# A change to a kernel

A Trainium2 kernel in raw Bass. Each change is traced through the code before it is run; then its result is given, and at the end why.

## The kernel

This version passes the check below. Parts that the changes do not touch are left out, as marked.

~~~python
import numpy as np
from contextlib import ExitStack
import concourse.bass as bass
from concourse import mybir
F32 = mybir.dt.float32
BF16 = mybir.dt.bfloat16
FP16 = mybir.dt.float16
U32 = mybir.dt.uint32
I32 = mybir.dt.int32
ALU = mybir.AluOpType
ACT = mybir.ActivationFunctionType
AX = mybir.AxisListType
P = 128
B, T, D = 4, 512, 256
TOK = B * T
NT = TOK // P
TPB = T // P
# ... lines 18 to 21 left out
QK = H0 * HD + HKV * HD
# ... lines 23 to 33 left out
NE, TOPK, NG, TOPG = 64, 8, 8, 4
# ... lines 35 to 38 left out
NBLK = (TOK * TOPK + NE * P) // P
BPN = 48
assert NBLK == TPB * BPN
NLOAD = NBLK + 4
ROW = D + NE
SCRATCH = {
    "qk_parts": ((B, NP_ * 2 + 2, P, T), BF16),
    "rows": ((TOK + P, ROW), F32),
    "y8": ((TOK * TOPK + NLOAD * P, D), F32),
# ... lines 48 to 50 left out
def sbuf(ctx, nc, name, shape, dt=F32):
    return ctx.enter_context(nc.sbuf_tensor(name, shape, dt))
def psum(ctx, nc, name, shape, dt=F32):
    return ctx.enter_context(nc.psum_tensor(name, shape, dt))
def sems(ctx, nc, *names):
    return [ctx.enter_context(nc.semaphore(n)) for n in names]
def prime(eng, *semaphores):
    for s in semaphores:
        eng.sem_inc(s, 1)
def apart(eng, sem):
    eng.sem_inc(sem, 1)
class Chain:
    def __init__(self, eng, sem):
        self.eng, self.sem, self.base, self.n = eng, sem, 0, 0
    def did(self, ins):
        ins.then_inc(self.sem, 1)
        self.n += 1
    def last(self):
        self.eng.wait_ge(self.sem, self.base + self.n)
    def step(self, ins):
        self.did(ins)
        self.last()
# ... lines 73 to 78 left out
def layer0_dense(nc, t, x_sb, v_pad):
    ctx = ExitStack()
    with ctx:
# ... lines 82 to 97 left out
        mv = sbuf(ctx, nc, "a_mv", [P, NT, 2])
        var = sbuf(ctx, nc, "a_var", [P, NT])
        std = sbuf(ctx, nc, "a_std", [P, NT])
        rstd = sbuf(ctx, nc, "a_rstd", [P, NT])
        xn = sbuf(ctx, nc, "a_xn", [P, TPB, D])
# ... lines 103 to 106 left out
        rest = sbuf(ctx, nc, "a_rest", [P, QK])
# ... lines 108 to 116 left out
        (const_in, had_in, wgu_in, wd_in, wqkv_in, scale_in, dve_step, pool_step, had_ready, had_copied,
         down_had, down_copied, var_ready, std_ready, xn_ready, xT_ready, xT_copied,
         qkv_ready, qkv_copied, parts_ready, partsT_ready, partsT_copied, stored, gu_ready,
         silu_ready, h_ready, down_ready, added, w_ready, v_clear) = sems(
            ctx, nc, *("a_" + s for s in (
                "const_in had_in wgu_in wd_in wqkv_in scale_in dve_step pool_step had_ready had_copied "
                "down_had down_copied var_ready std_ready xn_ready xT_ready xT_copied "
# ... lines 124 to 126 left out
        block = ctx.enter_context(nc.Block())
        @block.sync
        def _(sp):
            prime(sp, stored)
            sp.dma_start(had[:, :, :], t["had"]).then_inc(had_in, 16)
            for m, name in enumerate(("w_gateT", "w_upT")):
                sp.dma_start(w_raw[:, :, m, :],
                             t[name].rearrange("(k p) i -> p k i", p=P)).then_inc(wgu_in, 16)
            sp.dma_start(wd_raw[:, :, :], t["w_downT"].rearrange("(j p) d -> p j d", p=P))\
              .then_inc(wd_in, 16)
            with sp.Fori(0, B) as n:
                sp.wait_ge(partsT_copied, 1 + (n + 1) * TPB)
                sp.dma_start(t["qk_parts"][bass.ds(n, 1)].rearrange("b m p s -> p (b m) s"),
                             stage[:, :, :]).then_inc(stored, 16)
            sp.wait_ge(stored, 1 + B * 16)
        @block.gpsimd
        def _(pool):
            pool.memset(v_pad[:, :, :, :], 0.0).then_inc(v_clear, 1)
            pool.wait_ge(v_clear, 1)
            pool.memset(v_pad[:, :, :, HD:HD + 1], 1.0).then_inc(v_clear, 1)
            ch = Chain(pool, pool_step)
            pool.wait_ge(down_copied, 1)
            src, dst = wd_a, wd_b
            for h in (1, 2, 4):
                a = src[:, :, :].rearrange("p (u r h) d -> p u r (h d)", r=2, h=h)
                o = dst[:, :, :].rearrange("p (u r h) d -> p u r (h d)", r=2, h=h)
                ch.did(nc.gpsimd.tensor_tensor(o[:, :, 0, :], a[:, :, 0, :], a[:, :, 1, :], ALU.add))
                ch.step(nc.gpsimd.tensor_tensor(o[:, :, 1, :], a[:, :, 0, :], a[:, :, 1, :], ALU.subtract))
                src, dst = dst, src
            pool.wait_ge(scale_in, 64)
            for j in range(NI0):
                ch.did(nc.gpsimd.tensor_scalar(dst[:, j, :], src[:, j, :], su_dp[:, j:j + 1], None,
                                               ALU.mult))
            ch.last()
            scale = ws_dp[:, :].rearrange("p (a d) -> p a d", a=1).to_broadcast([P, NI0, D])
            nc.gpsimd.tensor_tensor(w_down[:, :, :], dst[:, :, :], scale, ALU.mult).then_inc(w_ready, 1)
        @block.scalar
        def _(act):
# ... lines 165 to 172 left out
            for b in range(B):
                act.dma_start(x_sb[:, TPB * b:TPB * (b + 1), :],
                              t["x"][T * b:T * (b + 1), :].rearrange("(i p) d -> p i d", p=P))\
                   .then_inc(x_in[b], 16)
            act.dma_start(ident[:, :], t["ident"]).then_inc(const_in, 16)
            act.dma_start(identb[:, :], t["identb"]).then_inc(const_in, 16)
            act.dma_start(rope[:, :, :, :], t["rope"]).then_inc(const_in, 16)
# ... lines 180 to 183 left out
            for m in range(KD):
                for w in range(2):
                    for c in range(2):
                        s = (m * 2 + w) * 2 + c
                        act.wait_ge(had_ready, s + 1)
                        nc.scalar.activation(w_gu[:, m, w, c * 512:(c + 1) * 512], ps_gu[:, s % 4, :],
                                             ACT.Copy, scale=su_ug[:, m:m + 1]).then_inc(had_copied, 1)
# ... lines 191 to 196 left out
            with act.Fori(0, B) as n:
# ... lines 198 to 215 left out
                for i in range(NI0):
# ... lines 217 to 221 left out
                    nc.scalar.activation(sg[:, i % 2, :], ps_gu[:, 2 * (i % 2), :], ACT.Silu,
                                         scale=ws_ug[:, 1, i:i + 1]).then_inc(silu_ready, 1)
# ... lines 224 to 227 left out
        @block.vector
        def _(dve):
            prime(dve, parts_ready, h_ready, added)
            ch = Chain(dve, dve_step)
            for i in range(NT):
                if i % TPB == 0:
                    dve.wait_ge(x_in[i // TPB], 16)
                ch.did(nc.vector.bn_stats(stats[:, i, :], x_sb[:, i, :]))
            ch.last()
            for i in range(NT):
                ch.did(nc.vector.bn_aggr(mv[:, i, :], stats[:, i, :]))
            ch.last()
            nc.vector.tensor_scalar(var[:, :], mv[:, :, 1], EPS, None, ALU.add).then_inc(var_ready, 1)
            dve.wait_ge(std_ready, 1)
            ch.step(nc.vector.reciprocal(rstd[:, :], std[:, :]))
            dve.wait_ge(const_in, 48)
            PER = TPB * 10
            with dve.Fori(0, B) as n:
                ch.enter(n, PER)
                dve.wait_ge(xT_ready, 1 + n * TPB)
                for i in range(TPB):
                    xi = x_sb[:, bass.ds(n * TPB + i, 1), :].rearrange("p a d -> p (a d)")
                    nc.vector.tensor_scalar(
                        xn[:, i, :], xi, mv[:, bass.ds(n * TPB + i, 1), 0:1].rearrange("p a b -> p (a b)"),
                        rstd[:, bass.ds(n * TPB + i, 1)], ALU.subtract, ALU.mult).then_inc(xn_ready, 1)
                def rotate(i):
# ... lines 254 to 259 left out
                    ch.did(nc.vector.tensor_tensor(rot[:, :].rearrange("p (h c) -> p h c", c=HD),
                                                   q3, cos, ALU.mult))
                    for r in range(2):
                        ch.did(nc.vector.tensor_tensor(
                            b4[:, :, :, r], q4[:, :, :, 1 - r],
                            sin[:, :, :, r].to_broadcast([P, QK // HD, HD // 2]), ALU.mult))
                    ch.last()
# ... lines 267 to 273 left out
                    ch.did(nc.vector.tensor_copy(pq[:, 0, :], rot[:, 0:nq]))
                    ch.step(nc.vector.tensor_copy(pk[:, 0, :], rot[:, nq:]))
                    ch.did(nc.vector.tensor_tensor(rest[:, 0:nq], rot[:, 0:nq], pq[:, 0, :], ALU.subtract))
                    ch.step(nc.vector.tensor_tensor(rest[:, nq:], rot[:, nq:], pk[:, 0, :], ALU.subtract))
                    ch.did(nc.vector.tensor_copy(pq[:, 1, :], rest[:, 0:nq]))
                    ch.step(nc.vector.tensor_copy(pk[:, 1, :], rest[:, nq:]))
                    nc.vector.tensor_tensor(pq[:, 2, :], rest[:, 0:nq], pq[:, 1, :], ALU.subtract)\
                      .then_inc(parts_ready, 1)
                    nc.vector.tensor_tensor(pk[:, 2, :], rest[:, nq:], pk[:, 1, :], ALU.subtract)\
                      .then_inc(parts_ready, 1)
                def gate(i):
# ... lines 285 to 287 left out
                    nc.vector.scalar_tensor_tensor(hT[:, i, :], ps_gu[:, 2 * (i % 2) + 1, :],
                                                   ws_ug[:, 0, i:i + 1], sg[:, i % 2, :],
                                                   ALU.mult, ALU.mult).then_inc(h_ready, 1)
# ... lines 291 to 298 left out
                for i in range(TPB):
                    xi = x_sb[:, bass.ds(n * TPB + i, 1), :].rearrange("p a d -> p (a d)")
# ... lines 301 to 304 left out
        @block.tensor
        def _(pe):
# ... lines 307 to 327 left out
            pe.wait_ge(const_in, 48)
            pe.wait_ge(wqkv_in, 48)
            with pe.Fori(0, B) as n:
                pe.wait_ge(added, 1 + n * TPB)
                for i in range(TPB):
                    pe.wait_ge(xn_ready, n * TPB + i + 1)
                    if i >= 2:
                        pe.wait_ge(xT_copied, n * TPB + i - 1)
                    for k in range(KD):
                        ins = nc.tensor.transpose(ps_x[:, i % 2, k * P:(k + 1) * P],
                                                  xn[:, i, k * P:(k + 1) * P], ident[:, :])
# ... lines 339 to 380 left out
def layer0_attention(nc, t, v_pad, yn):
    ctx = ExitStack()
    with ctx:
# ... lines 384 to 402 left out
        (const_in, mask_in, waits, step, max_ready, max_done, max_kept, heads_done, mT_ready, m_split, m_in,
         st_ready, exp_done, pv_done, y_copied, yT_ready, norm_done) = sems(
            ctx, nc, *("b_" + s for s in (
                "const_in mask_in waits step max_ready max_done max_kept heads_done mT_ready m_split m_in "
# ... lines 407 to 409 left out
        block = ctx.enter_context(nc.Block())
# ... lines 411 to 414 left out
        @block.sync
        def _(sp):
# ... lines 417 to 452 left out
            sp.dma_start(ident[:, :], t["ident"]).then_inc(const_in, 16)
            sp.dma_start(identb[:, :], t["identb"]).then_inc(const_in, 16)
            sp.dma_start(causal[:, :], t["causal"]).then_inc(const_in, 16)
# ... lines 456 to 464 left out
        @block.scalar
        def _(act):
            prime(act, exp_done, y_copied)
            for b in range(B):
                with act.Fori(0, REP) as h:
                    hi = h + b * REP
                    def copy_y(G):
                        act.wait_ge(pv_done, 1 + hi * 2 + G + 1)
                        act.wait_ge(yT_ready, 1 + hi * 2)
                        nc.scalar.activation(y_raw[:, G, :], ps_y[:, :], ACT.Copy).then_inc(y_copied, 1)
                    act.wait_ge(pv_done, 1 + hi * 2)
                    for g in range(HKV):
                        gi = hi * HKV + g
                        for u in range(3):
                            act.wait_ge(st_ready, gi * 3 + u + 1)
                            n = UCOL[u + 1] - UCOL[u]
                            nc.scalar.activation(probs[:, g, UCOL[u]:UCOL[u + 1]], ps_e[:, u, 0:n],
                                                 ACT.Exp, scale=SCALE0).then_inc(exp_done, 1)
                        if g == 6:
                            copy_y(0)
                    copy_y(1)
        @block.vector
        def _(dve):
            prime(dve, norm_done, max_done, max_kept)
            dve.wait_ge(mask_in, 16)
            for ph in range(B + 1):
                with dve.Fori(0, REP) as h:
                    hi = h + (ph - 1) * REP if ph else h
                    def normalize(G):
# ... lines 494 to 501 left out
                        nc.vector.tensor_tensor(o, y[:, :, :, 0:HD],
                                                rden[:, :, :].rearrange("p a (j c) -> p a j c", c=1)
                                                .to_broadcast([P, TPB, 4, HD]),
                                                ALU.mult).then_inc(norm_done, 1)
# ... lines 506 to 533 left out
                if ph < B:
                    dve.wait_ge(mT_ready, ph + 1)
                    base = ph * 2
                    nc.vector.tensor_scalar(negmaxT[:, :], ps_t[:, 0, :], -1.0, None, ALU.mult)\
# ... lines 538 to 543 left out
                    nc.vector.tensor_tensor(m_rest[:, :], negmaxT[:, :], m_parts[:, 0, :],
                                            ALU.subtract).then_inc(heads_done, 1)
# ... lines 546 to 548 left out
                    nc.vector.tensor_tensor(m_parts[:, 2, :], m_rest[:, :], m_parts[:, 1, :],
                                            ALU.subtract).then_inc(m_split, 1)
        @block.tensor
        def _(pe):
            prime(pe, pv_done, yT_ready)
            for ph in range(B + 1):
# ... lines 555 to 629 left out
                if ph < B:
                    pe.wait_ge(max_kept, 1 + (ph + 1) * REP)
                    if ph == 0:
                        pe.wait_ge(const_in, 48)
# ... lines 634 to 637 left out
def layer1_front(nc, t, x_sb, yn, xT, logits):
    ctx = ExitStack()
    with ctx:
# ... lines 641 to 644 left out
        xn = sbuf(ctx, nc, "c_xn", [P, NT, D])
        stats = sbuf(ctx, nc, "c_stats", [P, NT, 6])
        mv = sbuf(ctx, nc, "c_mv", [P, NT, 2])
        var = sbuf(ctx, nc, "c_var", [P, NT])
        std = sbuf(ctx, nc, "c_std", [P, NT])
        rstd = sbuf(ctx, nc, "c_rstd", [P, NT])
# ... lines 651 to 654 left out
        (w_in, step, yT_ready, yT_copied, o_ready, x_added, var_ready, std_ready, rstd_ready, xn_ready,
         xn_stored, xT_ready, xT_copied, r_ready, r_copied) = sems(
            ctx, nc, *("c_" + s for s in (
                "w_in step yT_ready yT_copied o_ready x_added var_ready std_ready rstd_ready xn_ready "
                "xn_stored xT_ready xT_copied r_ready r_copied").split()))
        block = ctx.enter_context(nc.Block())
        @block.sync
        def _(sp):
            sp.dma_start(ident[:, :], t["ident"]).then_inc(w_in, 16)
            for w, name in ((w_o, "woT"), (w_r, "routerT")):
                sp.dma_start(w[:, :, :], t[name].rearrange("(k p) i -> p k i", p=P)).then_inc(w_in, 16)
            for n in range(NT):
# ... lines 667 to 678 stand in the diff
                act.wait_ge(yT_ready, n + 1)
                if n >= 2:
                    act.wait_ge(o_ready, n - 1)
                nc.scalar.activation(yT[:, n % 2, :], ps_yT[:, n % 2, 0:D], ACT.Copy).then_inc(yT_copied, 1)
            def root(b):
                act.wait_ge(var_ready, b + 1)
                nc.scalar.activation(std[:, b * TPB:(b + 1) * TPB], var[:, b * TPB:(b + 1) * TPB],
                                     ACT.Sqrt).then_inc(std_ready, 1)
            def copy_xT(n):
                act.wait_ge(xT_ready, n + 1)
                nc.scalar.activation(xT[:, n, :], ps_xT[:, n % 2, 0:D], ACT.Copy).then_inc(xT_copied, 1)
            def copy_r(n):
                act.wait_ge(r_ready, n + 1)
                nc.scalar.activation(logits[:, n, :], ps_r[:, n % 2, 0:NE], ACT.Copy).then_inc(r_copied, 1)
            for n in range(TPB):
                copy_yT(n)
            root(0)
            for b in range(B):
                for n in range(b * TPB, (b + 1) * TPB):
                    if n + TPB < NT:
                        copy_yT(n + TPB)
                    copy_xT(n)
                    if n:
                        copy_r(n - 1)
                if b + 1 < B:
                    root(b + 1)
            copy_r(NT - 1)
        @block.vector
        def _(dve):
            ch = Chain(dve, step)
            V = nc.vector
            for b in range(B):
                tiles = range(b * TPB, (b + 1) * TPB)
                for n in tiles:
                    dve.wait_ge(o_ready, n + 1)
                    V.tensor_tensor(x_sb[:, n, :], x_sb[:, n, :], ps_o[:, n % 2, 0:D], ALU.add)\
                     .then_inc(x_added, 1)
                    if n > b * TPB:
                        dve.wait_ge(x_added, n)
                        ch.did(V.bn_stats(stats[:, n - 1, :], x_sb[:, n - 1, :]))
                n = (b + 1) * TPB - 1
                dve.wait_ge(x_added, n + 1)
                ch.step(V.bn_stats(stats[:, n, :], x_sb[:, n, :]))
                for n in tiles:
                    ch.did(V.bn_aggr(mv[:, n, :], stats[:, n, :]))
                ch.last()
                s = slice(b * TPB, (b + 1) * TPB)
# ... lines 726 to 731 stand in the diff
            def transpose_y(n):
                if n >= 2:
                    pe.wait_ge(yT_copied, n - 1)
                for k in range(KD):
                    ins = nc.tensor.transpose(ps_yT[:, n % 2, k * P:(k + 1) * P],
                                              yn[:, n, k * P:(k + 1) * P], ident[:, :])
# ... lines 738 to 746 left out
            def transpose_x(n):
                pe.wait_ge(xn_ready, n + 1)
                if n >= 2:
                    pe.wait_ge(xT_copied, n - 1)
                for k in range(KD):
                    ins = nc.tensor.transpose(ps_xT[:, n % 2, k * P:(k + 1) * P],
                                              xn[:, n, k * P:(k + 1) * P], ident[:, :])
# ... lines 754 to 768 left out
                    if n + TPB + 1 < NT:
                        transpose_y(n + TPB + 1)
                    output(n + TPB)
                transpose_x(n)
                if n:
                    router(n - 1)
            router(NT - 1)
# ... lines 776 to 787 stand in the diff
        zeros = sbuf(ctx, nc, "d_zeros", [P, ROW])
        val = sbuf(ctx, nc, "d_val", [P, NT, NE])
        v8 = sbuf(ctx, nc, "d_v8", [P, NT, 8])
        w = sbuf(ctx, nc, "d_w", [P, NT, NE])
        is_pad = sbuf(ctx, nc, "d_is_pad", [P, NLOAD])
        code = sbuf(ctx, nc, "d_code", [P, NLOAD])
        token = sbuf(ctx, nc, "d_token", [P, NLOAD], I32)
        rank = sbuf(ctx, nc, "d_rank", [P, NLOAD], I32)
        row = sbuf(ctx, nc, "d_row", [P, NLOAD])
        pad_row = sbuf(ctx, nc, "d_pad_row", [P, NLOAD])
# ... lines 798 to 805 left out
        gs = sbuf(ctx, nc, "d_gs", [P, NT, NG])
        gm = sbuf(ctx, nc, "d_gm", [P, NT, NG])
        m8 = sbuf(ctx, nc, "d_m8", [P, NT, 8])
        sel = sbuf(ctx, nc, "d_sel", [P, NT, NE])
        selb = sbuf(ctx, nc, "d_selb", [P, NT, NE], BF16)
        wsum = sbuf(ctx, nc, "d_wsum", [P, NT])
        nb = sbuf(ctx, nc, "d_nb", [P, 3, NE])
# ... lines 813 to 818 stand in the diff
        oh_b = sbuf(ctx, nc, "d_oh_b", [P, NOH, NLOAD], FP16)
        ps_cum = psum(ctx, nc, "d_ps_cum", [P, 2, 512])
# ... lines 821 to 842 stand in the diff
            sp.dma_start(w_qkv[:, :, :], t["w_qkv1T"].rearrange("(k p) i -> p k i", p=P)).then_inc(wqkv_in, 16)
# ... lines 844 to 850 stand in the diff
            sp.wait_ge(zeroed, 1)
            sp.dma_start(t["rows"][TOK:TOK + P, :], zeros[:, :]).then_inc(cleared, 16)
            sp.wait_ge(w_ready, 1)
            sp.dma_start(t["rows"][0:TOK, D:ROW].rearrange("(n p) e -> p n e", p=P), w[:, :, :])\
              .then_inc(w_out, 16)
            sp.wait_ge(be_ready, 1)
            sp.dma_start(t["blocks"].rearrange("(c p) -> p c", p=P), be_i[:, :],
                         allow_slow_non_contiguous=True).then_inc(be_out, 16)
            sp.dma_start(t["blocks_f"].rearrange("(c p) -> p c", p=P), be[:, :],
                         allow_slow_non_contiguous=True).then_inc(be_out, 16)
            sp.wait_ge(be_out, 32)
            sp.dma_start(block_expert[:, :], t["blocks"].rearrange("(a c) -> a c", a=1))\
              .then_inc(be_in, 16)
            sp.dma_start(expert_f[:, :], t["blocks_f"].partition_broadcast(P)).then_inc(be_in, 16)
            sp.wait_ge(be_in, 32)
            sp.wait_ge(w_out, 16)
            sp.wait_ge(cleared, 16)
# ... lines 868 to 884 stand in the diff
            V = nc.vector
            def tt(out, a, b, op):
                ch.step(V.tensor_tensor(out, a, b, op))
            dve.wait_ge(bias_in, 16)
            dve.wait_ge(sig_done, 1)
            bc = bias[:, :].rearrange("p (a e) -> p a e", a=1).to_broadcast([P, NT, NE])
            tt(s4[:, :, :], sc[:, :, :], bc, ALU.add)
# ... lines 892 to 903 left out
            dve.wait_ge(const_in, 6 * 16)
            gg = [P, NT * NG, NG]
            mine = gs[:, :, :].rearrange("p n (g a) -> p (n g) a", a=1).to_broadcast(gg)
            for i in range(NT):
# ... lines 908 to 911 left out
                ch.did(V.tensor_tensor(a, others, mine[:, sl], ALU.is_ge))
                ch.did(V.tensor_tensor(b, others, mine[:, sl], ALU.is_gt))
            ch.last()
            for x, y in ((ta, 0), (tb, 1)):
                x4 = x[:, :].rearrange("p (n g) -> p n g", g=NG * NG)
                o = order[:, y:y + 1].rearrange("p a g h -> p a (g h)").to_broadcast([P, NT, NG * NG])
                tt(x4, x4, o, ALU.mult)
# ... lines 919 to 923 left out
            tt(ta[:, :].rearrange("p (x c) -> p x c", c=EPG), v,
               gm[:, :, :].rearrange("p n (g a) -> p (n g) a", a=1).to_broadcast([P, NT * NG, EPG]),
               ALU.mult)
            ch.step(V.tensor_scalar(ta[:, :], ta[:, :], 0.0, None, ALU.add))
            rep = tb[:, :].rearrange("p (n e) -> p n e", e=NE)
            for i in range(NT):
                ch.did(V.max(m8[:, i, :], tmp[:, i, :]))
            ch.last()
            for i in range(NT):
                ch.did(V.match_replace(rep[:, i, :], m8[:, i, :], tmp[:, i, :], -3e38))
            ch.last()
            tt(sel[:, :, :], tmp, rep, ALU.not_equal)
            V.tensor_copy(selb[:, :, :], sel[:, :, :]).then_inc(sel_ready, 1)
            tt(w[:, :, :], sc[:, :, :], sel[:, :, :], ALU.mult)
# ... lines 938 to 940 left out
            ch.step(V.tensor_scalar(wsum[:, :], wsum[:, :], RSCALE, None, ALU.mult))
            V.tensor_tensor(w[:, :, :], w[:, :, :],
                            wsum[:, :].rearrange("p (n a) -> p n a", a=1).to_broadcast([P, NT, NE]),
                            ALU.mult).then_inc(w_ready, 1)
            ch.did(V.tensor_scalar(pad_row[:, :], iota[:, :], float(P), pad_id[:, 1:2], ALU.mult, ALU.add))
            dve.wait_ge(cum_ready, 1)
            ch.step(V.tensor_scalar(nb[:, 0, :], ps_tot[:, 0:NE], (P - 1) / 2, 1.0 / P, ALU.add, ALU.mult))
# ... lines 948 to 950 left out
            for k in range(6):
                a, b = nb[:, src, :], nb[:, 1 + k % 2, :]
                ch.did(V.tensor_copy(b[:, 0:1 << k], a[:, 0:1 << k]))
# ... lines 954 to 956 left out
            ch.did(V.tensor_copy(last[0:1, :], incl[0:1, :]))
# ... lines 958 to 962 left out
            V.tensor_copy(be_i[:, :], be[:, :]).then_inc(be_ready, 1)
            tt(base, incl, nb[:, 0, :], ALU.subtract)
            ch.step(V.tensor_scalar(base, base, float(P), 1.0, ALU.mult, ALU.add))
            tt(val[:, :, :], ps_cum[:, :, :].rearrange("p a (n e) -> p (a n) e", e=NE),
               base.rearrange("p (a e) -> p a e", a=1).to_broadcast([P, NT, NE]), ALU.add)
            tt(val[:, :, :], val[:, :, :], sel[:, :, :], ALU.mult)
            for i in range(NT):
                ch.did(V.max(v8[:, i, :], val[:, i, :]))
            ch.last()
            ch.step(V.tensor_scalar(slot_i[:, :], v8[:, :, :].rearrange("p n k -> p (n k)"),
# ... lines 973 to 983 stand in the diff
            bits = code[:, :].bitcast(I32)
            ch.did(V.tensor_scalar(token[:, :], bits, 13, 2 * 1024 - 1,
                                   ALU.logical_shift_right, ALU.bitwise_and))
            ch.did(V.tensor_scalar(rank[:, :], bits, 24, None, ALU.logical_shift_right))
            ch.step(V.tensor_tensor(pad_row[:, :], pad_row[:, :], is_pad[:, :], ALU.mult))
            ch.did(V.scalar_tensor_tensor(inv[:, :], is_pad[:, :], pad_id[:, 0:1], token[:, :],
                                          ALU.mult, ALU.add))
            ch.step(V.scalar_tensor_tensor(row[:, :], token[:, :], float(TOPK), rank[:, :],
                                           ALU.mult, ALU.add))
            ch.step(V.scalar_tensor_tensor(dst[:, :], row[:, :], -60.0, pad_row[:, :],
                                           ALU.add, ALU.add))
        @block.tensor
        def _(pe):
# ... lines 997 to 1009 left out
            pe.wait_ge(const_in, 6 * 16)
            pe.wait_ge(sel_ready, 1)
            half = NT // 2
            for a in range(2):
# ... lines 1014 to 1016 left out
                last = (a + 1) * half - 1
                for i in range(last):
                    first = max(a * half, i + 1)
                    n = last + 1 - first
                    nc.tensor.matmul(ps_cum[:, a, (first - a * half) * NE:512].rearrange(
                                         "p (n e) -> p n e", e=NE),
                                     sums[:, 1, :], selb[:, i:i + 1, :].to_broadcast([P, n, NE]),
                                     start=False, stop=(i == last - 1), skip_group_check=True)
            for i in range(NT):
                ins = nc.tensor.matmul(ps_tot[:, 0:NE], sums[:, 1, :], selb[:, i, :],
                                       start=(i == 0), stop=(i == NT - 1))
            ins.then_inc(cum_ready, 1)
            for n in range(10, 14):
                qkv(n, 0)
# ... lines 1031 to 1040 stand in the diff
                                 start=(j == 0), stop=(j == NT * 8 - 1)).then_inc(oh_used, 1)
def layer1_experts(nc, t, x_sb, qkv1, block_expert, expert_f, inv, dst, last):
    ctx = ExitStack()
    with ctx:
        NS, NW, NY, NQ = 8, 8, 4, 4
        LEAD, NF = 2, 6
        PAIRS = B * (B + 1) // 2
        ident = sbuf(ctx, nc, "e_ident", [P, P])
        iota = sbuf(ctx, nc, "e_iota", [P, NE])
# ... lines 1050 to 1072 left out
        (const_in, w_ready, xT_ready, xT_copied, weighed, gu_ready, silu_ready, h_ready, hT_ready,
         hT_copied, y_ready, y_copied, waits, step, s_ready, e_ready, y1_ready, yT_ready,
         yT_copied, o_ready) = sems(
            ctx, nc, *("e_" + s for s in (
                "const_in w_ready xT_ready xT_copied weighed gu_ready silu_ready h_ready hT_ready "
# ... lines 1078 to 1082 left out
        block = ctx.enter_context(nc.Block())
# ... lines 1084 to 1089 left out
        def add_up(eng, E, i, did, done):
            f, n = i % NF, 4 * (done_of(i)[1] - 1)
            eng.wait_ge(y8_in[f], (i // NF + 1) * 16)
            for half in (4, 2, 1):
                n += 1
                E.tensor_tensor(y8[:, f, 0:half * D], y8[:, f, 0:half * D],
                                y8[:, f, half * D:2 * half * D], ALU.add).then_inc(did, 1)
                eng.wait_ge(did, n)
            n += 1
            E.tensor_tensor(x_sb[:, i, :], x_sb[:, i, :], y8[:, f, 0:D], ALU.add).then_inc(did, 1)
            eng.wait_ge(did, n)
            eng.sem_inc(done, 1)
# ... lines 1102 to 1109 left out
        @block.sync
        def _(sp):
            sp.dma_start(ident[:, :], t["ident"]).then_inc(const_in, 16)
            sp.dma_start(iota[:, :], t["iota_f"].partition_broadcast(P)).then_inc(const_in, 16)
            sp.dma_start(w_o[:, :, :], t["wo1T"].rearrange("(k p) i -> p k i", p=P))\
              .then_inc(const_in, 16)
            def landed(e):
                sp.wait_ge(w_in[e % NW], (e // NW + 1) * 32)
                sp.sem_inc(w_ready, 1)
            for e in range(NE):
                s = e % NW
                if e >= NW:
                    blocks = sp.value_load(last[0:1, e - NW:e - NW + 1], min_val=1, max_val=NBLK)
                    sp.wait_ge(y_ready, blocks)
                sp.dma_start(w_gu[:, s].rearrange("p k i -> p (k i)"),
                             t["e_gu"][e].rearrange("p k i -> p (k i)")).then_inc(w_in[s], 16)
                sp.dma_start(w_d[:, s].rearrange("p k d -> p (k d)"),
                             t["e_down"][e].rearrange("p k d -> p (k d)")).then_inc(w_in[s], 16)
                if e:
                    landed(e - 1)
            landed(NE - 1)
            for b in range(NY):
                sp.wait_ge(y_out[b], NBLK // NY * 16)
            for i in range(NT):
                f = i % NF
                if i >= NF:
                    sp.wait_ge(*done_of(i - NF))
                sp.dma_start(y8[:, f, :],
                             t["y8"][i * P * TOPK:(i + 1) * P * TOPK].rearrange("(p k) d -> p (k d)", k=TOPK))\
                  .then_inc(y8_in[f], 16)
        @block.gpsimd
        def _(pool):
            def gather(j):
                pool.indirect_dma_start(x[:, j % NS, :], None, t["rows"],
                                        bass.IndirectOffsetOnAxis(inv[:, j:j + 1], 0))\
                    .then_inc(x_in[j % NS], 16)
            def refill(j):
                pool.wait_ge(xT_ready, j - NS + 1)
                pool.wait_ge(weighed, j - NS + 1)
                apart(pool, waits)
                gather(j)
            for j in range(NS):
                gather(j)
            for j in range(NS, NS + LEAD):
                refill(j)
            for j in range(NBLK):
                pool.wait_ge(y_copied, j + 1)
                pool.indirect_dma_start(t["y8"], bass.IndirectOffsetOnAxis(dst[:, j:j + 1], 0),
                                        y[:, j % NY, :], None).then_inc(y_out[j % NY], 16)
                if j + NS + LEAD < NBLK:
                    refill(j + NS + LEAD)
        @block.scalar
        def _(act):
            def silu(j):
                act.wait_ge(gu_ready, j + 1)
                if j >= 2:
                    act.wait_ge(h_ready, j - 1)
                nc.scalar.activation(sg[:, j % 2, :], ps_gu[:, j % 2, 0:INTER1], ACT.Silu)\
                  .then_inc(silu_ready, 1)
            def copy_y(j):
                act.wait_ge(y_ready, j + 1)
                act.wait_ge(weighed, j + 1)
                if j >= NY:
                    act.wait_ge(y_out[j % NY], j // NY * 16)
                nc.scalar.activation(y[:, j % NY, :], ps_y[:, 0:D], ACT.Copy,
                                     scale=weight[:, j % NQ:j % NQ + 1]).then_inc(y_copied, 1)
            for j in range(NBLK + 2):
                n, l, k = part(j) if j < NBLK else (0, 0, None)
                if j < NBLK:
                    silu(j)
                if k == 10:
                    act.wait_ge(yT_ready, n * B + l + 1)
                    nc.scalar.activation(yT[:, :, :], ps_yT[:, 0:D].rearrange("p (k c) -> p k c", k=KD),
                                         ACT.Copy).then_inc(yT_copied, 1)
                if k == 5:
                    act.wait_ge(s_ready, n * B + B)
                    nc.scalar.activation(e1[:, :, :], s1[:, :, :], ACT.Exp,
                                         scale=SCALE1).then_inc(e_ready, 1)
                if j >= 2:
                    copy_y(j - 2)
            for i in range(NT):
                act.wait_ge(*done_of(i))
                act.dma_start(t["out"][i * P:(i + 1) * P, :], x_sb[:, i, :]).then_inc(stored, 16)
            act.wait_ge(stored, NT * 16)
        @block.vector
        def _(dve):
# ... lines 1196 to 1200 left out
            def weigh(j):
# ... lines 1202 to 1205 left out
                V.scalar_tensor_tensor(pick[:, :], iota[:, :], expert_f[:, j:j + 1],
                                       x[:, j % NS, D:ROW], ALU.is_equal, ALU.mult,
                                       accum_out=weight[:, j % NQ:j % NQ + 1]).then_inc(weighed, 1)
            def gate(j):
# ... lines 1210 to 1212 left out
                V.tensor_tensor(h[:, j % 2, :], sg[:, j % 2, :], ps_gu[:, j % 2, INTER1:2 * INTER1],
                                ALU.mult).then_inc(h_ready, 1)
# ... lines 1215 to 1219 left out
            def attention(n, l, k):
# ... lines 1221 to 1226 left out
                if k == 0:
                    ch.step(V.tensor_tensor(prod[:, 0:m, :], cols(l, l + 1, 0).to_broadcast([P, m, D]),
                                            cols(0, m, 1), ALU.mult))
# ... lines 1230 to 1233 left out
                if k == 3:
                    ch.step(V.tensor_reduce(mx[:, :], s.rearrange("p m h -> p h m"),
                                            AX.X, ALU.max))
                    V.tensor_tensor(s, s,
                                    mx[:, :].rearrange("p (a h) -> p a h", a=1).to_broadcast([P, m, H1]),
                                    ALU.subtract).then_inc(s_ready, 1)
                if k == 6:
# ... lines 1241 to 1244 left out
                    ch.step(V.tensor_tensor(e, e,
                                            mx[:, :].rearrange("p (a h) -> p a h", a=1)
                                            .to_broadcast([P, m, H1]), ALU.mult))
                if k == 7:
                    ch.step(V.tensor_tensor(
# ... lines 1250 to 1252 left out
                        .to_broadcast([P, m, H1, DH1]), ALU.mult))
# ... lines 1254 to 1256 left out
                if k == 11:
                    dve.wait_ge(o_ready, i + 1)
                    o = x_sb[:, :, :].rearrange("p (l n) d -> p l n d", n=TPB)[:, l, n, :]
# ... lines 1260 to 1273 left out
            for i in range(NT):
                if i % 3 != 2:
                    add_up(dve, V, i, dve_step, x_done_a)
                else:
                    dve.wait_ge(summed, i // 3 + 1)
                    V.tensor_tensor(x_sb[:, i, :], x_sb[:, i, :], ps_gu[:, i // 3 % 2, 0:D], ALU.add)\
                     .then_inc(x_done_b, 1)
        @block.tensor
        def _(pe):
            pe.wait_ge(const_in, 48)
# ... lines 1284 to 1357 left out
def kernel_program(nc, t):
    ctx = ExitStack()
    with ctx:
        x_sb = sbuf(ctx, nc, "x_sb", [P, NT, D])
        yn = sbuf(ctx, nc, "yn", [P, NT, D])
        with nc.sbuf_tensor("v_pad", [P, NT, HKV, VW], F32) as v_pad:
            layer0_dense(nc, t, x_sb, v_pad)
            layer0_attention(nc, t, v_pad, yn)
        qkv1 = sbuf(ctx, nc, "qkv1", [P, NT, 3 * D])
        inv = sbuf(ctx, nc, "inv", [P, NLOAD], U32)
        dst = sbuf(ctx, nc, "dst", [P, NLOAD], U32)
        block_expert = sbuf(ctx, nc, "block_expert", [1, 2 * P], I32)
        expert_f = sbuf(ctx, nc, "expert_f", [P, 2 * P])
        last = sbuf(ctx, nc, "last", [1, NE], I32)
        with nc.sbuf_tensor("logits", [P, NT, NE], F32) as logits, \
                nc.sbuf_tensor("xT", [P, NT, KD * P], F32) as xT:
            layer1_front(nc, t, x_sb, yn, xT, logits)
            layer1_routing(nc, t, logits, xT, qkv1, block_expert, expert_f, inv, dst, last)
        layer1_experts(nc, t, x_sb, qkv1, block_expert, expert_f, inv, dst, last)
def constants():
    c = {}
    h = np.array([[1.0]])
    while h.shape[0] < P:
        h = np.block([[h, h], [h, -h]])
    c["had"] = np.stack([h / 16, -h / 16, h / 32], axis=1).astype(np.float32)
    c["ident"] = np.eye(P, dtype=np.float32)
    causal = np.where(np.arange(P)[None, :] > np.arange(P)[:, None], -3e38, 0.0)
    c["mask"] = np.concatenate([np.zeros((P, T - P)), causal], axis=1).astype(np.float32)
    c["causal"] = causal.T.astype(np.dtype("bfloat16"))
    before = np.arange(P)[:, None] < np.arange(P)[None, :]
    c["sums"] = np.stack([before, np.ones((P, P))], axis=1).astype(np.dtype("bfloat16"))
# ... lines 1389 to 1396 stand in the diff
    c["iota"] = np.arange(NLOAD).astype(np.float16)
    pad = np.zeros((2, SROWS - MROW, T))
    pad[1, 0:NP_] = 1.0
    c["pad"] = pad.astype(np.dtype("bfloat16"))
    c["identb"] = np.eye(P).astype(np.dtype("bfloat16"))
    theta = (1.0 / 10000.0 ** (np.arange(0, HD, 2, dtype=np.float32) / HD)).astype(np.float32)
    freqs = np.arange(T, dtype=np.float32)[:, None] * theta[None, :]
    cos = np.repeat(np.cos(freqs), 2, axis=1)
    sin = np.stack([-np.sin(freqs), np.sin(freqs)], axis=-1).reshape(T, HD)
    c["rope"] = np.stack([cos, sin], axis=1).astype(np.float32).reshape(TPB, P, 2, HD)\
        .transpose(1, 0, 2, 3)
    return c
def kernel(**inputs):
# ... lines 1410 to 1415 left out
    given["x"] = a["L0_attn_x"].reshape(TOK, D)
# ... lines 1417 to 1425 left out
    given["e_gu"] = _np.concatenate(
        [a[key].reshape(NE, INTER1, KD, P).transpose(0, 3, 2, 1)
         for key in ("L1_ffn_gate_proj", "L1_ffn_up_proj")], axis=-1)
    given["e_down"] = a["L1_ffn_down_proj"].reshape(NE, D, 2, HI1).transpose(0, 3, 2, 1)
# ... lines 1430 to 1440 left out
    return r.results[0]["out"].reshape(B, T, D)
~~~

## The check

Each version is built for the chip and then run in the instruction-level simulator with its race detector on. The run must end, and the outputs must be finite and agree with the reference within bounds. A version can fail by a data race, a semaphore race, a deadlock, NaN or inf, wrong values, a read of memory that it has not written, or a refusal by the build. The simulator fills memory that was never written with NaN and refuses most reads of bytes that still belong to an earlier tile.

## Change 1, to the kernel above

~~~diff
--- before.py
+++ after.py
@@ -667,12 +667,6 @@
                 sp.wait_ge(xn_ready, n + 1)
                 sp.dma_start(t["rows"][n * P:(n + 1) * P, 0:D], xn[:, n, :]).then_inc(xn_stored, 16)
             sp.wait_ge(xn_stored, NT * 16)
-        @block.gpsimd
-        def _(pool):
-            for n in range(NT):
-                pool.wait_ge(rstd_ready, n // TPB + 1)
-                nc.gpsimd.tensor_scalar(xn[:, n, :], x_sb[:, n, :], mv[:, n, 0:1], rstd[:, n:n + 1],
-                                        ALU.subtract, ALU.mult).then_inc(xn_ready, 1)
         @block.scalar
         def _(act):
             def copy_yT(n):
@@ -726,6 +720,10 @@
                 V.tensor_scalar(var[:, s], mv[:, s, 1], EPS, None, ALU.add).then_inc(var_ready, 1)
                 dve.wait_ge(std_ready, b + 1)
                 V.reciprocal(rstd[:, s], std[:, s]).then_inc(rstd_ready, 1)
+                dve.wait_ge(rstd_ready, b + 1)
+                for n in tiles:
+                    V.tensor_scalar(xn[:, n, :], x_sb[:, n, :], mv[:, n, 0:1], rstd[:, n:n + 1],
+                                    ALU.subtract, ALU.mult).then_inc(xn_ready, 1)
         @block.tensor
         def _(pe):
             pe.wait_ge(w_in, 48)
@@ -776,12 +774,12 @@
 def layer1_routing(nc, t, logits, xT, qkv1, block_expert, expert_f, inv, dst, last):
     ctx = ExitStack()
     with ctx:
-        NOH, POOL = 10, 5
+        NOH, EACH = 10, 4
         w_qkv = sbuf(ctx, nc, "d_w_qkv", [P, KD, 3 * D])
         sums = sbuf(ctx, nc, "d_sums", [P, 2, P], BF16)
         order = sbuf(ctx, nc, "d_order", [P, 2, NG, NG])
         bias = sbuf(ctx, nc, "d_bias", [P, NE])
-        tok_id = sbuf(ctx, nc, "d_tok_id", [P, NT])
+        code_id = sbuf(ctx, nc, "d_code_id", [P, 2, NT * 8])
         iota = sbuf(ctx, nc, "d_iota", [P, NLOAD], FP16)
         blk_id = sbuf(ctx, nc, "d_blk_id", [P, 2])
         pad_id = sbuf(ctx, nc, "d_pad_id", [P, 2])
@@ -813,6 +811,9 @@
         slot_i = sbuf(ctx, nc, "d_slot_i", [P, NT * 8], I32)
         pos_i = sbuf(ctx, nc, "d_pos_i", [P, 2, NT * 8], I32)
         pos = sbuf(ctx, nc, "d_pos", [P, 2, NT * 8])
+        neg_pos = sbuf(ctx, nc, "d_neg_pos", [P, 2, NT * 8])
+        off_p = sbuf(ctx, nc, "d_off_p", [P, 2, P], FP16)
+        off_b = sbuf(ctx, nc, "d_off_b", [P, 2, NLOAD], FP16)
         be = sbuf(ctx, nc, "d_be", [P, 2])
         be_i = sbuf(ctx, nc, "d_be_i", [P, 2], I32)
         oh_p = sbuf(ctx, nc, "d_oh_p", [P, NOH, P], FP16)
@@ -821,22 +822,13 @@
         ps_tot = psum(ctx, nc, "d_ps_tot", [P, 512])
         ps_inv = psum(ctx, nc, "d_ps_inv", [P, 512])
         ps_qkv = psum(ctx, nc, "d_ps_qkv", [P, 2, 2, 512])
-        (bias_in, const_in, step, sig_done, sel_ready, cum_ready, pos_ready, oh_ready, oh_ready_pool, oh_used, be_ready, be_out,
+        (bias_in, const_in, step, sig_done, sel_ready, cum_ready, pos_ready, oh_ready, off_ready, oh_ready_act, oh_used, be_ready, be_out,
          be_in, w_ready, w_out, zeroed, cleared, wqkv_in, qkv_ready, qkv_copied) = sems(
             ctx, nc, *("d_" + s for s in (
-                "bias_in const_in step sig_done sel_ready cum_ready pos_ready oh_ready oh_ready_pool oh_used be_ready be_out "
+                "bias_in const_in step sig_done sel_ready cum_ready pos_ready oh_ready off_ready oh_ready_act oh_used be_ready be_out "
                 "be_in w_ready w_out zeroed cleared wqkv_in qkv_ready qkv_copied").split()))
         block = ctx.enter_context(nc.Block())
-        def slot_code(j):
-            i, k = j // 8, j % 8
-            return 2.0 ** (2 * k + i // (NT // 2) - 7)
-        def one_hots(eng, E, j, ready):
-            if j >= NOH:
-                eng.wait_ge(oh_used, j - NOH + 1)
-            E.tensor_scalar(oh_p[:, j % NOH, :], iota[:, 0:P], pos[:, 0, j:j + 1],
-                            tok_id[:, j // 8:j // 8 + 1], ALU.is_equal, ALU.mult).then_inc(ready, 1)
-            E.tensor_scalar(oh_b[:, j % NOH, :], iota[:, :], pos[:, 1, j:j + 1], slot_code(j),
-                            ALU.is_equal, ALU.mult).then_inc(ready, 1)
+        ON_ACT = [j for j in range(NT * 8) if j % EACH == EACH - 1]
         @block.sync
         def _(sp):
             sp.dma_start(bias[:, :], t["router_bias"].partition_broadcast(P)).then_inc(bias_in, 16)
@@ -844,7 +836,7 @@
             sp.dma_start(sums[:, :, :], t["sums"]).then_inc(const_in, 16)
             sp.dma_start(order[:, :, :, :].rearrange("p a g h -> p (a g h)"),
                          t["order"].partition_broadcast(P)).then_inc(const_in, 16)
-            sp.dma_start(tok_id[:, :], t["tok_id"]).then_inc(const_in, 16)
+            sp.dma_start(code_id[:, :, :], t["code_id"]).then_inc(const_in, 16)
             sp.dma_start(iota[:, :], t["iota"].partition_broadcast(P)).then_inc(const_in, 16)
             sp.dma_start(blk_id[:, :], t["blk_id"]).then_inc(const_in, 16)
             sp.dma_start(pad_id[:, :], t["pad_id"]).then_inc(const_in, 16)
@@ -868,17 +860,43 @@
         @block.gpsimd
         def _(pool):
             pool.memset(zeros[:, :], 0.0).then_inc(zeroed, 1)
-            pool.wait_ge(const_in, 6 * 16)
-            pool.wait_ge(pos_ready, 1)
-            for j in range(POOL - 1, NT * 8, POOL):
-                one_hots(pool, nc.gpsimd, j, oh_ready_pool)
         @block.scalar
         def _(act):
             nc.scalar.activation(sc[:, :, :], logits[:, :, :], ACT.Sigmoid).then_inc(sig_done, 1)
-            for n in range(NT):
+            def copy_qkv(n):
                 act.wait_ge(qkv_ready, n + 1)
                 nc.scalar.activation(qkv1[:, n, :].rearrange("p (a c) -> p a c", a=2),
                                      ps_qkv[:, n % 2, :, 0:384], ACT.Copy).then_inc(qkv_copied, 1)
+            def offsets(a):
+                j = ON_ACT[a]
+                if a >= 2:
+                    act.wait_ge(oh_ready_act, 2 * (a - 1))
+                nc.scalar.activation(off_p[:, a % 2, :], iota[:, 0:P], ACT.Abs,
+                                     bias=neg_pos[:, 0, j:j + 1]).then_inc(off_ready, 1)
+                nc.scalar.activation(off_b[:, a % 2, :], iota[:, :], ACT.Abs,
+                                     bias=neg_pos[:, 1, j:j + 1]).then_inc(off_ready, 1)
+            def one_hots(a):
+                j = ON_ACT[a]
+                act.wait_ge(off_ready, 2 * (a + 1))
+                if j >= NOH:
+                    act.wait_ge(oh_used, j - NOH + 1)
+                nc.scalar.activation(oh_p[:, j % NOH, :], off_p[:, a % 2, :], ACT.Relu,
+                                     bias=code_id[:, 0, j:j + 1], scale=code_id[:, 1, j:j + 1])\
+                   .then_inc(oh_ready_act, 1)
+                nc.scalar.activation(oh_b[:, j % NOH, :], off_b[:, a % 2, :], ACT.Relu,
+                                     bias=1.0, scale=-1.0).then_inc(oh_ready_act, 1)
+            for n in range(10):
+                copy_qkv(n)
+            act.wait_ge(const_in, 6 * 16)
+            act.wait_ge(pos_ready, 1)
+            offsets(0)
+            rest = {0: 10, 1: 11, 2: 12, 3: 13, 48 // EACH: 14, 96 // EACH: 15}
+            for a in range(len(ON_ACT)):
+                if a + 1 < len(ON_ACT):
+                    offsets(a + 1)
+                one_hots(a)
+                if a in rest:
+                    copy_qkv(rest[a])
         @block.vector
         def _(dve):
             ch = Chain(dve, step)
@@ -973,11 +991,18 @@
                                     -1.0, None, ALU.add))
             ch.did(V.tensor_scalar(pos_i[:, 0, :], slot_i[:, :], P - 1, None, ALU.bitwise_and))
             ch.step(V.tensor_scalar(pos_i[:, 1, :], slot_i[:, :], 7, None, ALU.logical_shift_right))
-            V.tensor_copy(pos[:, :, :], pos_i[:, :, :]).then_inc(pos_ready, 1)
-            dve.wait_ge(pos_ready, 1)
+            ch.did(V.tensor_copy(pos[:, :, :], pos_i[:, :, :]))
+            V.tensor_scalar(neg_pos[:, :, :], pos_i[:, :, :], -1.0, None, ALU.mult).then_inc(pos_ready, 1)
+            ch.last()
             for j in range(NT * 8):
-                if j % POOL != POOL - 1:
-                    one_hots(dve, V, j, oh_ready)
+                if j % EACH == EACH - 1:
+                    continue
+                if j >= NOH:
+                    dve.wait_ge(oh_used, j - NOH + 1)
+                V.tensor_scalar(oh_p[:, j % NOH, :], iota[:, 0:P], pos[:, 0, j:j + 1],
+                                code_id[:, 0, j:j + 1], ALU.is_equal, ALU.mult).then_inc(oh_ready, 1)
+                V.tensor_scalar(oh_b[:, j % NOH, :], iota[:, :], pos[:, 1, j:j + 1], None,
+                                ALU.is_equal).then_inc(oh_ready, 1)
             dve.wait_ge(oh_used, NT * 8)
             ch.did(V.tensor_scalar(is_pad[:, :], ps_inv[:, 0:NLOAD], 0.0, None, ALU.is_equal))
             ch.step(V.tensor_copy(code[:, :], ps_inv[:, 0:NLOAD]))
@@ -1031,10 +1056,10 @@
                 qkv(n, 1)
             rest = {24: (14, 0), 48: (14, 1), 72: (15, 0), 96: (15, 1)}
             for j in range(NT * 8):
-                if j % POOL == POOL - 1:
-                    pe.wait_ge(oh_ready_pool, 2 * (j // POOL + 1))
+                if j % EACH == EACH - 1:
+                    pe.wait_ge(oh_ready_act, 2 * (j // EACH + 1))
                 else:
-                    pe.wait_ge(oh_ready, 2 * (j - j // POOL + 1))
+                    pe.wait_ge(oh_ready, 2 * (j - j // EACH + 1))
                 if j in rest:
                     qkv(*rest[j])
                 nc.tensor.matmul(ps_inv[:, 0:NLOAD], oh_p[:, j % NOH, :], oh_b[:, j % NOH, :],
@@ -1389,8 +1414,10 @@
     g = np.arange(NG)
     c["order"] = np.stack([g[None, :] < g[:, None], g[None, :] > g[:, None]])\
         .astype(np.float32).reshape(-1)
-    c["tok_id"] = (1 + (np.arange(P)[:, None] + P * (np.arange(NT)[None, :] % (NT // 2))) / 1024.0)\
-        .astype(np.float32)
+    tok_id = 1 + (np.arange(P)[:, None] + P * (np.arange(NT)[None, :] % (NT // 2))) / 1024.0
+    scale = 2.0 ** (2 * np.arange(8)[None, :] + np.arange(NT)[:, None] // (NT // 2) - 7)
+    code = (tok_id[:, :, None] * scale[None, :, :]).reshape(P, NT * 8)
+    c["code_id"] = np.stack([code, -code], axis=1).astype(np.float32)
     c["pad_id"] = (np.arange(P)[:, None] + np.array([TOK, TOK * TOPK + 60])).astype(np.float32)
     c["iota_f"] = np.arange(NE).astype(np.float32)
     c["blk_id"] = (np.arange(P)[:, None] + P * np.arange(2)[None, :]).astype(np.float32)
~~~

### Trace

1. Hunks in order.
   - layer1_front: the gpsimd block that wrote `xn` is removed.
   - Vector: the same `tensor_scalar` now follows `V.reciprocal`, after a wait on `rstd_ready`.
   - layer1_routing: `POOL = 5` becomes `EACH = 4`, and `tok_id` [P,16] becomes `code_id` [P,2,128].
   - New buffers are `neg_pos`, `off_p` and `off_b`. `oh_ready_pool` gives way to `off_ready` and `oh_ready_act`. Helpers `slot_code` and `one_hots` go, and `ON_ACT` is added.
   - Sync: one DMA is replaced by another.
   - Gpsimd keeps only the `zeros` memset.
   - Scalar: copies of qkv 0..9, then offsets and one-hots, interleaved with copies 10..15.
   - Vector: it writes `pos` and `neg_pos`, and makes the one-hots with j % 4 != 3.
   - Tensor: the wait counts change.
   - Constants: `code_id` replaces `tok_id`.

2. `xn` on Vector. Inputs are `x_sb`, `mv` and `rstd`. For b=0 the loop waits `x_added` up to n+1=4, so all four tiles have landed. `ch.last()` covers `mv`. `dve.wait_ge(rstd_ready, b + 1)` covers `rstd`, which is needed because the Trainium skill's Vector page says a [P,1] statistic is read stale without a semaphore. Each tile of `xn` is written once, and both Sync and Tensor wait `xn_ready, n + 1`. The increments come from one strict FIFO engine, so value n+1 means tile n is complete.

3. Can moving that work into the Vector queue close a cycle? After xn 0..3, Vector waits `o_ready` 5. Tensor's printed loop does `output(n + TPB)` and then `transpose_x(n)`. `transpose_x(0)` needs `xn_ready` 1, which needs only batch 0: `var_ready` 1, and `root(0)` after `copy_yT(0..3)`. For batch 1, `o_ready` 8 needs output(7), which sits behind transpose_x(0..2) and wants xn 0..2, already issued. Scalar's `root(1)` follows `copy_xT(3)` and `copy_r(2)`, which batch 0 feeds. The last batch has b=3, where output(15) sits behind transpose_x(8..10), fed by batch 2. There is no cycle. No other line waits on the removed Pool block.

4. DMA count. The transfers on `const_in` are sums, order, code_id, iota, blk_id and pad_id, six in all, which matches `6 * 16`. `code_id` on the host is `code` of (P,128), stacked on axis 1 to (P,2,128) float32, equal to the tile. The lines that declare the DRAM inputs are left out, so whether names follow the `constants()` keys is unseen. Scalar and Vector both wait for 96 before reading it.

5. Values on Vector. `oh_p` becomes (iota == pos) * code, stored as fp16. The code is (1 + m/1024) * 2^e, with m in 0..1023 and e = 2k + a - 7 in -7..8. Ten fraction bits fit fp16, the largest value is below 512 and the smallest is 2^-7, so the store is exact. `oh_b` is 0 or 1. The product equals the old tok_id * slot_code, so the `ps_inv` sums and the bit decode are unchanged.

6. Values on Scalar. `off_p = |iota - pos|` is at most 127. `off_b` has NLOAD = 192 + 4 = 196 columns and distances up to 195. Both are exact integers in fp16. Then `Relu(-code * d + code)` gives code at d=0, exactly 0 at d=1 and negative clamped to 0 beyond. `Relu(1 - d)` gives 1 or 0. Abs and Relu have a 1-ULP table budget; on these integers and ten-bit codes that leaves the fp16 rounding exact.

7. Operand legality. The scalar-engine page allows bias and scale as immediates or [P,1] pointers, so `bias=neg_pos[:, 0, j:j + 1]`, the pair of `code_id` pointers and `bias=1.0, scale=-1.0` fit. The builder's way of holding the immediate 1.0 is not printed. Everything is SBUF to SBUF. The `neg_pos` multiply takes int32 below 192, exact in fp32.

8. `pos` and `neg_pos` visibility. `pos_i` is finished by `ch.step`, whose count includes the previous `ch.did`. `pos` is counted in the chain and `ch.last()` waits for it before the one-hots. `neg_pos` carries `pos_ready`, and only Scalar reads it, after `act.wait_ge(pos_ready, 1)`. Every byte of [P,2,128] is written.

9. Offset ring of 2.
   - a=0: written before the loop with no wait.
   - Trip 0: offsets(1), then one_hots(0) waits `off_ready` 2.
   - Trip 1: offsets(2) reuses slot 0 after `oh_ready_act >= 2`, meaning one_hots(0) read both halves.
   - Trip 10: offsets(11) waits 20, so one_hots(9) is complete, and slot 1 is its slot.
   - Last: one_hots(31) waits 64 of 64.
   Could offsets(a+1), already issued, satisfy one_hots(a)'s threshold early? Scalar is strict FIFO, so the first 2(a+1) increments belong to offsets 0..a. That closes the semaphore question too.

10. One-hot ring of 10. Slot 3 is written by Scalar (j=3), then Vector (j=13, waits `oh_used` 4), then Scalar (j=23, waits 14). Each wait means matmul j-10 has completed, and that matmul waited for its own writer, so write-after-write across engines is ordered as well.
    Tensor counts: j=0 wants `oh_ready` 2; j=3 wants act 2; j=4 wants 2*(4-1+1)=8, for items 0,1,2,4; j=64 wants 2*(64-16+1)=98; j=126 wants 2*(126-31+1)=192, the total of 96 items; j=127 wants act 64. All agree.

11. Deadlock between qkv copies and one-hots. Tensor's `qkv` body is left out; two `ps_qkv` slots imply that qkv(n) needs copy n-2. Scalar copies 0..9, then stalls for `pos_ready`. Vector needs `cum_ready`, which precedes qkv(10) in Tensor's order; the earlier ones need copies only up to 7.
    - Trip 0 (j=3) has no `oh_used` wait, then copy 10.
    - Trip 1 (j=7) has none either, then copy 11.
    - Trip 2 (j=11) waits `oh_used` 2, so Tensor must already be in its loop. That requires qkv(12) and qkv(13), needing copies 10 and 11, both issued earlier. This is tight but free.
    - Copies 12 and 13 follow trips 2 and 3; j=15 needs `oh_used` 6.
    - Tensor j=24 starts qkv(14), which needs copy 12.
    - Trip 12 (j=51) needs `oh_used` 42, then copy 14 waits for qkv(14,1) at Tensor j=48, which needs Scalar only to j=47, trip 11.
    - Tensor j=72 needs copy 13.
    - Trip 24 (j=99) is followed by copy 15, fed at Tensor j=96, whose last Scalar item is j=95, trip 23.
    No cycle remains, and all 16 copies are made: 10 + 6.

12. PSUM and space. Scalar one-hots touch no PSUM. qkv copies read bank pairs guarded as before by `qkv_ready`. Added SBUF is 960 + 1024 + 512 + 784 bytes, small beside the printed tiles. Removing Pool's part leaves `zeroed` still incremented by the memset, and no waiter on `oh_ready_pool` survives.

13. Weighing. No fault was found. The riskiest new access is Scalar's reuse of `off_p`/`off_b` and of the shared one-hot slots, closed by `act.wait_ge(oh_ready_act, 2 * (a - 1))` and `act.wait_ge(oh_used, j - NOH + 1)`. The residual doubt is the unseen `qkv` waits and the immediate bias. The forecast is that it will pass.

Verdict before the run: it passes the check (chance of passing: 88 in 100).

### Result

The version passed the check. It also gave the right result on a Trainium2 chip.

## Why change 1 passed

A near version deadlocked:

~~~text
DeadlockException: Deadlock detected!
simulate(): machine quiescent with 57 timeline(s) still parked — deadlock:
  core 0 I-6048: parked on SemWait { wait: SyncWait { sync_type: semaphore, id: 190, ant_name: Some("d_qkv_ready"), wait_mode: sem_ge_imm, wait_value: Some(15), wait_reg: None }, receive_overhead_ns: 8 }
  core 0 I-6502: parked on SemWait { wait: SyncWait { sync_type: semaphore, id: 181, ant_name: Some("d_oh_used"), wait_mode: sem_ge_imm, wait_value: Some(32), wait_reg: None }, receive_overhead_ns: 7 }
[cut]
~~~

From that version to this one:

~~~diff
--- before.py
+++ after.py
@@ -891,5 +891,5 @@
             act.wait_ge(pos_ready, 1)
             offsets(0)
-            rest = {0: 10, 1: 11, 2: 12, 3: 13, 24 // EACH: 14, 96 // EACH: 15}
+            rest = {0: 10, 1: 11, 2: 12, 3: 13, 48 // EACH: 14, 96 // EACH: 15}
             for a in range(len(ON_ACT)):
                 if a + 1 < len(ON_ACT):
~~~

The place most easily broken is the single in-order Scalar stream, which both copies `ps_qkv` out and makes every fourth one-hot. A copy must not wait for a Tensor step that itself needs a later Scalar one-hot. The rule comes from the code and the message.

In this version `48 // EACH` is 12, so `copy_qkv(14)` follows `one_hots(12)`, j=51. Tensor's second half of qkv 14 is at j=48 in its `rest`. Before it, Tensor needs Scalar one-hots only up to j=47, which is a=11 and already issued.

In the near version `24 // EACH` is 6, so the copy follows `one_hots(6)`, j=27. The message shows a wait for `d_qkv_ready` 15, which is `copy_qkv(14)`'s `n + 1`. The first half of qkv 14 runs at j=24 and the second only at j=48. The `qkv` body is left out, but the stall fits an increment after the second half.

Tensor then stops at j=31, needing `oh_ready_act` 16, while Scalar has made 7 pairs, or 14. So 31 matmuls have completed, j=0 to 30. The other printed wait, `d_oh_used` 32, fits Vector at j=41, since 41 - 10 + 1 = 32. Tensor's own wait is in the cut part, so its place is likely, derived from the code.

The trace in hindsight. The forecast was right. Step 11 decided it: it placed copy 14 after trip 12 and found that Tensor at j=48 needs Scalar only up to j=47, trip 11. Recounted, 51 - 10 + 1 = 42 and 47 is a=11, so both hold. Steps 9 and 10 gave the ring and wait counts, which also recount. 

Step 11 rested on the left-out `qkv` body, step 4 on the unseen DRAM declarations, and step 7 left the immediate bias open. The result settles that the names resolve, that the build takes the bias, and that the unseen waits close no cycle. The right result on the chip is reported for this version only.

To carry over. When work such as one-hots is moved onto an engine that also drains a PSUM ring, compare each interleaved copy's trip with the Tensor trip that finishes its data, and check that Tensor can reach that trip using only what the engine issued before the copy.
